# A change to a kernel

A Trainium2 kernel in raw Bass. Each change is traced through the code before it is run; then its result is given, and at the end why.

## The inputs

From the reference program:

~~~python
kernel_name = 'mk_vit_tower_d1_tok_img256_r4_f80869'
~~~

The reference program's inputs, by name, type and shape:

~~~text
x: float32 [16, 1, 224, 224]
L0_tok_W: float32 [64, 64]
L0_tok_b: float32 [64]
L0_attn_W_ih: float32 [64, 64]
L0_attn_W_hh: float32 [64, 64]
L0_attn_b_ih: float32 [64]
L0_attn_b_hh: float32 [64]
L0_ffn_gate_w: float32 [64, 16]
L0_ffn_gate_b: float32 [16]
L0_ffn_w1: float32 [16, 64, 128]
L0_ffn_b1: float32 [16, 128]
L0_ffn_w2: float32 [16, 128, 64]
L0_ffn_b2: float32 [16, 64]
L0_ffn_gamma: float32 [64]
L0_ffn_beta: float32 [64]
~~~

## The kernel

This version passes the check below. Parts that the changes do not touch are left out, as marked.

~~~python
import concourse.bass as bass
from concourse import mybir
from contextlib import ExitStack
def vit_tower_kernel(nc, x_in, tok, cell_w, cell_b, gate_w, gate_b,
                     w1, b1, w2, b2, gamma, beta, out):
    f32 = mybir.dt.float32
    f32r = mybir.dt.float32r
    i32 = mybir.dt.int32
    ALU = mybir.AluOpType
    ACT = mybir.ActivationFunctionType
    X = mybir.AxisListType.X
    D = cell_w.shape[2]
    STEPS = out.shape[0]
    P = out.shape[1]
    TILES = out.shape[2]
    TOK = P * TILES
    HALF = TOK // 2
    E = w1.shape[1]
    Q = E // 2
    F = w1.shape[2]
    K_IN = tok.shape[1] - 1
    PAIRS = (TILES + 1) // 2
    EVEN = 2 * PAIRS
    FIRST = P * PAIRS
    REST = TOK - FIRST
    EPS = 1e-5
    FAR = -1.0e30
    RING = 4
    LANES = 3
    PARTS = 4
    assert 2 * D == 128 and F == 128 and FIRST <= 512 and HALF <= 512 and EVEN * D <= 512
    assert Q % RING == 0 and (STEPS - 4) % 2 == 0
    gates_dram = nc.dram_tensor("gates_dram", (STEPS, E, EVEN * P), f32)
    h2_dram = nc.dram_tensor("h2_dram", (STEPS, P, TILES, D + 1), f32)
    ctx = ExitStack()
    with ctx:
        def sb(name, shape, dt=f32):
            return ctx.enter_context(nc.sbuf_tensor(name, shape, dt))
        def ps(name, banks):
            return ctx.enter_context(nc.psum_tensor(name, [128, 512 * banks], f32))
        def sem(name):
            return ctx.enter_context(nc.semaphore(name))
        tokt = sb("tokt", [D, K_IN + 1])
        tokw = sb("tokw", [K_IN + 1, D + 1])
# ... lines 45 to 52 left out
        b1c = sb("b1c", [F, E])
# ... lines 54 to 62 left out
        fold = sb("fold", [2 * D, D + 1])
        half_fold = sb("half_fold", [2 * D, 2, D + 1])
        cen = sb("cen", [P, TILES, D])
        sq = sb("sq", [P, LANES, TILES, D + 1])
        var = sb("var", [P, LANES, TILES])
        inv_std = sb("inv_std", [P, LANES, TILES])
        xcur = sb("xcur", [K_IN + 1, TOK])
        h1 = [sb(f"h1_{i}", [P, TILES, D + 1]) for i in range(2)]
        xn1 = sb("xn1", [P, TILES, D])
        state = sb("state", [2 * D, 2, FIRST])
# ... lines 73 to 81 left out
        gt = sb("gt", [2 * E, FIRST])
        spread = [sb(f"spread{i}", [2 * D, Q, TOK]) for i in range(2)]
        hexp = [sb(f"hexp{i}", [F, TOK]) for i in range(RING)]
# ... lines 85 to 90 left out
        pZ = [ps(f"pZ{i}", 2) for i in range(2)]
        pO = ps("pO", 2)
        pA = ps("pA", 1)
        pB = ps("pB", 1)
        class Chain:
            def __init__(self, name, stages):
                self.sem, self.stages = sem(name), stages.split()
            def wait(self, eng, step, stage):
                eng.wait_ge(self.sem, step * len(self.stages) + self.stages.index(stage) + 1)
        EMBED = Chain("embed_stage", "h1 kept square var rstd norm turned xn1t_odd xn1t")
        MIX = Chain("mix_stage", "pre hid_odd hid hid_turned h2 square var rstd x2 hi lo "
                                 "turned_a turned_b xt_a xt_b")
        GATE = Chain("gate_stage", "logits hi_part biased max1 hit1 ranked1 first1 best1 without "
                                   "max2 hit2 ranked2 first2 best2 diff exp den p1 p2 g1 g2 gates turned gt")
        CLOSE = Chain("close_stage", "turned center square var rstd norm gamma out")
        def at(t, steady, first=None, fill=None):
            slot = fill if known(t, 0) else first if known(t, 1) else None
            return steady if slot is None else slot
        embed_loaded = sem("embed_weights_loaded")
        cell_loaded = sem("cell_weights_loaded")
        gate_loaded = sem("w1_and_gate_weights_loaded")
        experts_loaded = sem("expert_weights_loaded")
        xload = sem("x_loaded")
        consts = sem("constants_set")
        rb_set = sem("rb_set")
        rank_set = sem("rank_set")
        gw_split = sem("gate_w_split")
        w1_split = sem("w1_split")
        tokw_made = sem("centred_embed_weights")
        h2_stored = sem("h2_stored")
        h2_loaded = sem("h2_loaded")
        h2b_set = sem("h2b_set")
        gt_stored = sem("gates_stored")
        spread_in = [sem(f"spread_loaded_{i}") for i in range(PARTS)]
        z_ready = sem("z_ready")
        h_ready = sem("h_ready")
        y_ready = sem("y_ready")
        p_ready = sem("product_ready")
        summed = sem("product_summed")
        stored = sem("out_stored")
        def halves(tensor):
            return tensor[:, :].rearrange("p (b c) -> p b c", b=2)[:, :, 0:HALF]
        def tiles_of(bank):
            return bank[0:P, 0:TILES * D].rearrange("p (i d) -> p i d", d=D)
        def tiles_and_mean(bank):
            return bank[0:P, 0:TILES * (D + 1)].rearrange("p (i d) -> p i d", d=D + 1)
        def over_d(ap):
            return ap.unsqueeze(2).to_broadcast([P, TILES, D])
        def over_e(ap):
            return ap.unsqueeze(2).to_broadcast([P, TILES, E])
        def over_tiles(ap, n):
            return ap.unsqueeze(1).to_broadcast([P, TILES, n])
        def known(value, bound):
            return isinstance(value, int) and value < bound
        def run(eng, body):
            body(-2, 0, mix=True, embed=True)
            body(-1, 1, gate=True, mix=True, embed=True)
            body(0, 0, experts=True, gate=True, mix=True, embed=True)
            for t in range(1, STEPS - 3, 2):
                body(t, 1, experts=True, gate=True, mix=True, embed=True, close=True)
                body(t + 1, 0, experts=True, gate=True, mix=True, embed=True, close=True)
            body(STEPS - 3, 1, experts=True, gate=True, mix=True, close=True)
            body(STEPS - 2, 0, experts=True, gate=True, close=True)
            body(STEPS - 1, 1, experts=True, close=True)
# ... lines 155 to 161 left out
        CELL_LOADED = 16 * len(cell_loads)
        GATE_LOADED = 16 * len(gate_loads)
        EXPERTS_LOADED = 16 * len(expert_loads)
        fills = [(fold[:, 0:D], -1.0 / D), (fold[:, D:D + 1], 1.0 / D), (xcur[K_IN:K_IN + 1, :], 1.0),
                 (ident[:, :], 0.0), (sq[:, :, :, D:D + 1], EPS), (nhalf[:, :], -0.5), (state[:, :, :], 0.0),
                 (gates[:, :, :], 0.0), (half_fold[:, :, :], 0.0)]
        FOLD_SET, ONES_SET, EPS_SET, STATE_SET = 4, 5, 7, 9
        RANK_SET, IDENT_SET, HALVES_SET = len(fills) + 3, len(fills) + 4, len(fills) + 6
        @block.sync
        def _(sp):
            def load_x(s):
                if not known(s, 1):
                    EMBED.wait(sp, s - 1, "h1")
                sp.dma_start(xcur[0:K_IN, :], x_in[:, bass.ds(s * TOK, TOK)]).then_inc(xload, 16)
            def keep_h2(s):
                MIX.wait(sp, s, "h2")
                sp.dma_start(h2_dram[bass.ds(s, 1), :, :, :].rearrange("s p i d -> (s p) i d"),
                             h2[:, :, :]).then_inc(h2_stored, 16)
            def fetch_h2(s):
                sp.wait_ge(h2_stored, 16 * s + 16)
                sp.dma_start(h2c[:, :, :], h2_dram[bass.ds(s, 1), :, :, :].rearrange("s p i d -> (s p) i d"))\
                    .then_inc(h2_loaded, 16)
            def spread_gates(s, par):
                GATE.wait(sp, s, "gt")
                rows = gates_dram[bass.ds(s, 1), :, :].rearrange("s e (i c) -> (s e) i c", i=PAIRS)
                for k in range(2):
                    n = TILES // 2 + 1 - k
                    sp.dma_start(rows[:, 0:n, k * P:(k + 1) * P],
                                 gt[k * E:(k + 1) * E, 0:n * P].rearrange("e (i p) -> e i p", p=P))\
                        .then_inc(gt_stored, 16)
                sp.wait_ge(gt_stored, 32 * s + 32)
                if not known(s, 2):
                    sp.wait_ge(p_ready, (s - 1) * 2 * Q)
                for part in range(PARTS):
                    for k in range(2):
                        q0, n = part * (Q // PARTS), Q // PARTS
                        src = gates_dram[bass.ds(s, 1), :, 0:TOK].rearrange("s (q k) n -> k s q n", k=2)[k]
                        sp.dma_start(spread[par][k * D:(k + 1) * D, q0:q0 + n, :],
                                     src[:, q0:q0 + n, :].to_broadcast([D, n, TOK])).then_inc(spread_in[part], 16)
            def store(s):
                CLOSE.wait(sp, s, "out")
                sp.dma_start(out[bass.ds(s, 1), :, :, :].rearrange("s p i d -> (s p) i d"), yo[:, :, :])\
                    .then_inc(stored, 16)
            def body(t, par, experts=False, gate=False, mix=False, embed=False, close=False):
                if embed and (known(t, 0) or not known(t, 1)):
                    load_x(t + 3)
                if known(t, -1):
                    for dst, src in expert_loads:
                        sp.dma_start(dst, src).then_inc(experts_loaded, 16)
                if close:
                    fetch_h2(t - 1)
                if mix:
                    keep_h2(t + 2)
                if known(t, 0) and gate:
                    load_x(t + 4)
                if gate:
                    spread_gates(t + 1, 1 - par)
                if close:
                    store(t - 1)
            load_x(0)
            for dst, src in embed_loads:
                sp.dma_start(dst, src).then_inc(embed_loaded, 16)
            for dst, src in cell_loads:
                sp.dma_start(dst, src).then_inc(cell_loaded, 16)
            for dst, src in gate_loads:
                sp.dma_start(dst, src).then_inc(gate_loaded, 16)
            run(sp, body)
            fetch_h2(STEPS - 1)
            store(STEPS - 1)
            sp.wait_ge(stored, 16 * STEPS + 16)
        @block.gpsimd
        def _(pool):
            for k, (dst, value) in enumerate(fills[:2]):
                if k:
                    pool.wait_ge(consts, k)
                nc.gpsimd.memset(dst, value).then_inc(consts, 1)
            for k in range(2):
                pool.wait_ge(consts, 2 + k)
                rows = fold[k * D:(k + 1) * D, 0:D]
                nc.gpsimd.affine_select(out=rows, in_=rows, compare_op=ALU.not_equal, fill=1.0 - 1.0 / D,
                                        base=0, pattern=[[-1, D]], channel_multiplier=1).then_inc(consts, 1)
            for k, (dst, value) in enumerate(fills[2:]):
                pool.wait_ge(consts, FOLD_SET + k)
                nc.gpsimd.memset(dst, value).then_inc(consts, 1)
            pool.wait_ge(consts, RANK_SET - 1)
            nc.gpsimd.iota(rank_i[:, :], pattern=[[-1, E]], base=E, channel_multiplier=0).then_inc(consts, 1)
            pool.wait_ge(consts, RANK_SET)
            nc.gpsimd.affine_select(out=ident[:, :], in_=ident[:, :], compare_op=ALU.not_equal, fill=1.0,
                                    base=0, pattern=[[-1, 128]], channel_multiplier=1).then_inc(consts, 1)
            for k in range(2):
                pool.wait_ge(consts, IDENT_SET + k)
                rows = slice((1 - k) * D, (2 - k) * D)
                nc.gpsimd.tensor_copy(half_fold[rows, k, :], fold[rows, :]).then_inc(consts, 1)
            pool.wait_ge(consts, HALVES_SET)
            nc.gpsimd.memset(yo[:, :, :], 0.0).then_inc(stored, 16)
            def rstd(chain, s, lane):
                chain.wait(pool, s, "var")
                nc.gpsimd.tensor_tensor(inv_std[:, lane, :], var[:, lane, :], nhalf[:, :], ALU.pow)\
                    .then_inc(chain.sem, 1)
            def add_beta(s):
                pool.wait_ge(experts_loaded, EXPERTS_LOADED)
                pool.wait_ge(h2_loaded, 16 * s + 16)
                nc.gpsimd.tensor_tensor(h2b[:, :, :], h2c[:, :, 0:D], over_tiles(bet[:, :], D), ALU.add)\
                    .then_inc(h2b_set, 1)
                pool.wait_ge(h2b_set, 2 * s + 1)
                nc.gpsimd.tensor_tensor(h2b[:, :, :], h2b[:, :, :], h2c[:, :, D:D + 1].to_broadcast([P, TILES, D]),
                                        ALU.add).then_inc(h2b_set, 1)
            def close_out(s):
                CLOSE.wait(pool, s, "norm")
                nc.gpsimd.tensor_tensor(yn[:, :, :], yn[:, :, :], over_tiles(gam[:, :], D), ALU.mult)\
                    .then_inc(CLOSE.sem, 1)
                CLOSE.wait(pool, s, "gamma")
                pool.wait_ge(h2b_set, 2 * s + 2)
                pool.wait_ge(stored, 16 * s + 16)
                nc.gpsimd.tensor_tensor(yo[:, :, :], yn[:, :, :], h2b[:, :, :], ALU.add).then_inc(CLOSE.sem, 1)
            def body(t, par, experts=False, gate=False, mix=False, embed=False, close=False):
                if close:
                    add_beta(t - 1)
                if mix:
                    rstd(MIX, t + 2, 1)
                if close:
                    rstd(CLOSE, t - 1, 2)
                if embed:
                    rstd(EMBED, t + 3, 0)
                if close:
                    close_out(t - 1)
            rstd(EMBED, 0, 0)
            run(pool, body)
            add_beta(STEPS - 1)
            rstd(CLOSE, STEPS - 1, 2)
            close_out(STEPS - 1)
        @block.scalar
        def _(act):
            def keep_h1(s, par):
                EMBED.wait(act, s, "h1")
                if not known(s, 2):
                    MIX.wait(act, s - 2, "h2")
                nc.scalar.activation(h1[par][:, :, :], tiles_and_mean(pB), ACT.Copy).then_inc(EMBED.sem, 1)
            def keep_xt(s, par):
                MIX.wait(act, s, "turned_b")
                if not known(s, 2):
                    act.wait_ge(summed, (s - 2) * Q + 1)
                nc.scalar.activation(xt[par][:, 0:FIRST], pA[:, 0:FIRST], ACT.Copy).then_inc(MIX.sem, 1)
                nc.scalar.activation(xt[par][:, FIRST:TOK], pB[:, 0:REST], ACT.Copy).then_inc(MIX.sem, 1)
            def square(chain, s, stage, lane, centred):
                chain.wait(act, s, stage)
                nc.scalar.activation(sq[:, lane, :, 0:D], centred, ACT.Square, scale=D ** -0.5).then_inc(chain.sem, 1)
            def close_center(s):
                CLOSE.wait(act, s, "turned")
                nc.scalar.activation(cen[:, :, :], tiles_of(pA), ACT.Copy).then_inc(CLOSE.sem, 1)
            def close_norm(s):
                CLOSE.wait(act, s, "rstd")
                for i in range(TILES):
                    last = nc.scalar.activation(yn[:, i, :], cen[:, i, :], ACT.Copy, scale=inv_std[:, 2, i:i + 1])
                last.then_inc(CLOSE.sem, 1)
            def keep_xn1t(s):
                EMBED.wait(act, s, "turned")
                if not known(s, 1):
                    MIX.wait(act, s - 1, "pre")
                if known(s, 1):
                    act.wait_ge(consts, STATE_SET)
                nc.scalar.activation(state[D:2 * D, 1, 0:REST], pA[D:2 * D, 0:REST], ACT.Copy).then_inc(EMBED.sem, 1)
                nc.scalar.activation(state[0:D, 0, :], pA[0:D, 0:FIRST], ACT.Copy).then_inc(EMBED.sem, 1)
            def new_hidden(s):
                MIX.wait(act, s, "pre")
                nc.scalar.activation(state[0:D, 1, 0:REST], pA[0:D, 0:REST], ACT.Tanh, bias=rb[0:D, 0:1])\
                    .then_inc(MIX.sem, 1)
                nc.scalar.activation(state[D:2 * D, 0, :], pA[D:2 * D, 0:FIRST], ACT.Tanh, bias=rb[D:2 * D, 0:1])\
                    .then_inc(MIX.sem, 1)
            def body(t, par, experts=False, gate=False, mix=False, embed=False, close=False):
                for u in range(E):
                    if experts:
                        n = t * E + u
                        act.wait_ge(z_ready, n + 1)
                        if not known(n, RING):
                            act.wait_ge(y_ready, t * E + 2 * (u // 2) - RING + 2)
                        nc.scalar.activation(hexp[u % RING][:, :].rearrange("p (b c) -> p b c", b=2),
                                             halves(pZ[u % 2]), ACT.Relu, bias=b1c[:, u:u + 1])\
                            .then_inc(h_ready, 1)
                    if gate and u == at(t, 1, first=5):
                        keep_xt(t + 1, 1 - par)
                    if gate and known(t, 0) and u == 1:
                        act.wait_ge(experts_loaded, EXPERTS_LOADED)
                    if embed and u == at(t, 5, first=9):
                        keep_h1(t + 3, 1 - par)
                    if mix and u == at(t, 2, first=6):
                        keep_xn1t(t + 2)
                    if mix and u == at(t, 3, first=7):
                        new_hidden(t + 2)
                    if gate and u == at(t, 6, first=10, fill=2):
                        GATE.wait(act, t + 1, "diff")
                        nc.scalar.activation(tv[:, 5, :], tv[:, 4, :], ACT.Exp).then_inc(GATE.sem, 1)
                    if gate and u == at(t, 10, first=13, fill=4):
                        GATE.wait(act, t + 1, "turned")
                        if not known(t, 0):
                            act.wait_ge(gt_stored, 32 * t + 32)
                        nc.scalar.activation(gt[:, :], pB[0:2 * E, 0:FIRST], ACT.Copy).then_inc(GATE.sem, 1)
                    if mix and u == at(t, 7, first=10):
                        square(MIX, t + 2, "h2", 1, h2[:, :, 0:D])
                    if close and u == 8:
                        close_center(t - 1)
                        square(CLOSE, t - 1, "center", 2, cen[:, :, :])
                    if embed and u == at(t, 9, first=11):
                        square(EMBED, t + 3, "kept", 0, h1[1 - par][:, :, 0:D])
                    if close and u == 14:
                        close_norm(t - 1)
                    if mix and u == at(t, 12, first=14):
                        MIX.wait(act, t + 2, "x2")
                        nc.scalar.activation(x2hl[:, :, 0, :], x2[:, :, :], ACT.Copy).then_inc(MIX.sem, 1)
            act.wait_ge(tokw_made, 1)
            nc.scalar.activation(tokw[:, :], pA[0:K_IN + 1, 0:D + 1], ACT.Copy).then_inc(tokw_made, 1)
            keep_h1(0, 0)
            square(EMBED, 0, "kept", 0, h1[0][:, :, 0:D])
            act.wait_ge(gate_loaded, GATE_LOADED)
            nc.scalar.activation(w1hi[:, :, :], w1f[:, :, :], ACT.Copy).then_inc(w1_split, 1)
            nc.scalar.activation(gwhl[:, 0:E], gwf[:, :], ACT.Copy).then_inc(gw_split, 1)
            act.wait_ge(rb_set, 1)
            run(act, body)
            close_center(STEPS - 1)
# ... lines 381 to 383 left out
        def _(dve):
            def norm_var(chain, s, lane):
                chain.wait(dve, s, "square")
                nc.vector.tensor_reduce(var[:, lane, :], sq[:, lane, :, :], X, ALU.add).then_inc(chain.sem, 1)
            def norm_scale(chain, s, lane, dst, centred):
                chain.wait(dve, s, "rstd")
                nc.vector.tensor_tensor(dst, centred, over_d(inv_std[:, lane, :]), ALU.mult)\
                    .then_inc(chain.sem, 1)
            def bias_logits(s):
                GATE.wait(dve, s, "logits")
                parts = pB[0:P, 0:TILES * 2 * E].rearrange("p (i k e) -> p k i e", e=E, k=2)
                nc.vector.tensor_tensor(lg[:, :, :], parts[:, 0, :, :], over_tiles(gbias[:, :], E), ALU.add)\
                    .then_inc(GATE.sem, 1)
                GATE.wait(dve, s, "hi_part")
                nc.vector.tensor_tensor(lg[:, :, :], parts[:, 1, :, :], lg[:, :, :], ALU.add).then_inc(GATE.sem, 1)
# ... lines 399 to 411 left out
            def find_first(s):
                find(s, 0)
                GATE.wait(dve, s, "best1")
                nc.vector.scalar_tensor_tensor(out=lg[:, :, :], in0=best[0][:, :, :], scalar=FAR, in1=lg[:, :, :],
                                               op0=ALU.mult, op1=ALU.add).then_inc(GATE.sem, 1)
            def find_second(s):
                find(s, 1)
                nc.vector.tensor_tensor(tv[:, 4, :], tv[:, 1, :], tv[:, 0, :], ALU.subtract).then_inc(GATE.sem, 1)
            def gate_weights(s):
                GATE.wait(dve, s, "exp")
                nc.vector.tensor_scalar(tv[:, 6, :], tv[:, 5, :], 1.0, None, ALU.add).then_inc(GATE.sem, 1)
                GATE.wait(dve, s, "den")
                nc.vector.reciprocal(tv[:, 7, :], tv[:, 6, :]).then_inc(GATE.sem, 1)
                GATE.wait(dve, s, "p1")
                nc.vector.tensor_tensor(tv[:, 8, :], tv[:, 5, :], tv[:, 7, :], ALU.mult).then_inc(GATE.sem, 1)
                GATE.wait(dve, s, "p2")
                nc.vector.tensor_tensor(best[0][:, :, :], best[0][:, :, :], over_e(tv[:, 7, :]), ALU.mult)\
                    .then_inc(GATE.sem, 1)
                nc.vector.tensor_tensor(best[1][:, :, :], best[1][:, :, :], over_e(tv[:, 8, :]), ALU.mult)\
                    .then_inc(GATE.sem, 1)
                GATE.wait(dve, s, "g2")
                nc.vector.tensor_tensor(gates[:, 0:TILES, :], best[0][:, :, :], best[1][:, :, :], ALU.add)\
                    .then_inc(GATE.sem, 1)
            def product(step, q, par):
                n = step * Q + q
                if q % (Q // PARTS) == 0:
                    dve.wait_ge(spread_in[q // (Q // PARTS)], (step + 1) * 2 * 16)
                if not known(n, RING):
                    dve.wait_ge(summed, n - RING + 1)
                for b in range(2):
                    dve.wait_ge(y_ready, 2 * n + b + 1)
                    nc.vector.scalar_tensor_tensor(
                        out=prod[q % RING][:, b * HALF:(b + 1) * HALF], in0=halves(pO)[:, b, :],
                        scalar=b2c[:, q:q + 1], in1=spread[par][:, q, b * HALF:(b + 1) * HALF],
                        op0=ALU.add, op1=ALU.mult).then_inc(p_ready, 1)
            def add(step, q, par):
                n = step * Q + q
                dve.wait_ge(p_ready, 2 * n + 2)
                if q == 0:
                    MIX.wait(dve, step, "xt_b")
                    sofar = xt[par][:, :].bitcast(f32)
                else:
                    dve.wait_ge(summed, n)
                    sofar = acc[par][:, :]
                nc.vector.tensor_tensor(acc[par][:, :], sofar, prod[q % RING][:, :], ALU.add).then_inc(summed, 1)
            def body(t, par, experts=False, gate=False, mix=False, embed=False, close=False):
                g, s, a, c = t + 1, t + 2, t + 3, t - 1
                for u in range(E):
                    if experts and u % 2 == 1:
                        if u > 1:
                            product(t, u // 2 - 1, par)
                        elif not known(t, 1):
                            product(t - 1, Q - 1, 1 - par)
                        if u > 3:
                            add(t, u // 2 - 2, par)
                        elif not known(t, 1):
                            add(t - 1, Q - 2 + u // 2, 1 - par)
                    if mix and u == at(t, 0, first=4):
                        norm_scale(EMBED, s, 0, xn1[:, :, :], h1[par][:, :, 0:D])
                    if known(t, -1) and u == 1:
                        dve.wait_ge(w1_split, 1)
                        nc.vector.tensor_tensor(w1lo[:, :, :], w1f[:, :, :], w1hi[:, :, :].bitcast(f32), ALU.subtract)\
                            .then_inc(w1_split, 1)
                        dve.wait_ge(gw_split, 1)
                        nc.vector.tensor_tensor(gwhl[:, E:2 * E], gwf[:, :], gwhl[:, 0:E].bitcast(f32), ALU.subtract)\
                            .then_inc(gw_split, 1)
                    if gate and u == at(t, 3, first=7):
                        bias_logits(g)
                        find_first(g)
                    if gate and known(t, 0) and u == 4:
                        find_second(g)
                        gate_weights(g)
                    if mix and u == at(t, 5, first=9):
                        MIX.wait(dve, s, "hid_turned")
                        if not known(s, 1):
                            dve.wait_ge(h2_stored, 16 * s)
                        nc.vector.tensor_tensor(h2[:, :, :], tiles_and_mean(pA), h1[par][:, :, :], ALU.add)\
                            .then_inc(MIX.sem, 1)
                    if gate and not known(t, 0) and u == at(t, 5, first=9):
                        find_second(g)
                    if gate and not known(t, 0) and u == at(t, 7, first=11):
                        gate_weights(g)
                    if mix and u == at(t, 9, first=11):
                        norm_var(MIX, s, 1)
                    if close and u == 10:
                        norm_var(CLOSE, c, 2)
                    if embed and u == at(t, 11, first=12, fill=15):
                        norm_var(EMBED, a, 0)
                    if mix and u == at(t, 12, first=13):
                        norm_scale(MIX, s, 1, x2[:, :, :], h2[:, :, 0:D])
                    if mix and u == at(t, 14, first=15):
                        MIX.wait(dve, s, "hi")
                        nc.vector.tensor_tensor(x2hl[:, :, 1, :], x2[:, :, :], x2hl[:, :, 0, :].bitcast(f32),
                                                ALU.subtract).then_inc(MIX.sem, 1)
            dve.wait_ge(consts, EPS_SET)
            norm_var(EMBED, 0, 0)
            dve.wait_ge(cell_loaded, CELL_LOADED)
# ... lines 509 to 520 left out
        def _(pe):
            pe.wait_ge(embed_loaded, 16 * len(embed_loads))
            pe.wait_ge(consts, FOLD_SET)
            nc.tensor.matmul(pA[0:K_IN + 1, 0:D + 1], tokt[:, :], fold[0:D, :], start=True, stop=True)\
                .then_inc(tokw_made, 1)
            pe.wait_ge(consts, ONES_SET)
            pe.wait_ge(tokw_made, 2)
            def embed_in(s):
                pe.wait_ge(xload, 16 * s + 16)
                if not known(s, 2):
                    GATE.wait(pe, s - 2, "gt" if known(s, 3) else "biased")
                elif not known(s, 1):
                    EMBED.wait(pe, s - 1, "xn1t")
                for i in range(TILES):
                    last = nc.tensor.matmul(tiles_and_mean(pB)[:, i, :], xcur[:, i * P:(i + 1) * P], tokw[:, :],
                                            start=True, stop=True)
                last.then_inc(EMBED.sem, 1)
            def embed_turn(s):
                EMBED.wait(pe, s, "norm")
                if not known(s, 1):
                    MIX.wait(pe, s - 1, "xt_b")
                for i in range(PAIRS):
                    n = min(2, TILES - 2 * i)
                    last = nc.tensor.transpose(pA[0:n * D, i * P:(i + 1) * P],
                                               xn1[:, 2 * i:2 * i + n, :].rearrange("p a d -> p (a d)"),
                                               ident[0:P, 0:P])
                last.then_inc(EMBED.sem, 1)
            def recur(s):
                EMBED.wait(pe, s, "xn1t")
                nc.tensor.matmul(pA[D:2 * D, 0:FIRST], cell[:, 0, :], state[:, 0, :], start=True, stop=True)
                nc.tensor.matmul(pA[0:D, 0:REST], cell[:, 1, :], state[:, 1, 0:REST], start=True, stop=True)\
                    .then_inc(MIX.sem, 1)
            def hidden_turn(s):
                MIX.wait(pe, s, "hid")
                for i in range(TILES):
                    last = nc.tensor.matmul(tiles_and_mean(pA)[:, i, :],
                                            state[:, i % 2, (i // 2) * P:(i // 2 + 1) * P], half_fold[:, i % 2, :],
                                            start=True, stop=True)
                last.then_inc(MIX.sem, 1)
            def x2_turn(s):
                MIX.wait(pe, s, "lo")
                if not known(s, 1):
                    GATE.wait(pe, s - 1, "gt")
                if not known(s, 3):
                    CLOSE.wait(pe, s - 3, "center")
                for bank, first, end in ((pA, 0, PAIRS), (pB, PAIRS, TILES)):
                    for i in range(first, end):
                        last = nc.tensor.transpose(bank[:, (i - first) * P:(i - first + 1) * P],
                                                   x2hl[:, i, :, :].bitcast(f32).rearrange("p a d -> p (a d)"),
                                                   ident[0:P, 0:P])
                    last.then_inc(MIX.sem, 1)
            def logits(s, par):
                MIX.wait(pe, s, "xt_b")
                if known(s, 1):
                    pe.wait_ge(gw_split, 2)
                for i in range(TILES):
                    last = nc.tensor.matmul(pB[0:P, i * 2 * E:(i + 1) * 2 * E], xt[par][:, i * P:(i + 1) * P],
                                            gwhl[:, :], start=True, stop=True)
                last.then_inc(GATE.sem, 1)
            def gates_turn(s, embed):
                GATE.wait(pe, s, "gates")
                if embed:
                    EMBED.wait(pe, s + 2, "kept")
                for i in range(PAIRS):
                    last = nc.tensor.transpose(pB[0:2 * E, i * P:(i + 1) * P],
                                               gates[:, 2 * i:2 * i + 2, :].rearrange("p a e -> p (a e)"),
                                               ident[0:P, 0:P])
                last.then_inc(GATE.sem, 1)
            def first_layer(t, e, par):
                n = t * E + e
                if e == 0:
                    MIX.wait(pe, t, "xt_b")
                if known(n, 1):
                    pe.wait_ge(w1_split, 2)
                if not known(n, 2):
                    pe.wait_ge(h_ready, n - 1)
                for b in range(2):
                    for k, w in enumerate((w1hi, w1lo)):
                        last = nc.tensor.matmul(halves(pZ[e % 2])[:, b, :], w[:, e, :],
                                                xt[par][:, b * HALF:(b + 1) * HALF], start=(k == 0), stop=(k == 1))
                last.then_inc(z_ready, 1)
            def second_layer(t, q):
                n = t * Q + q
                pe.wait_ge(h_ready, 2 * n + 2)
                for b in range(2):
                    if not known(n, 1):
                        pe.wait_ge(p_ready, 2 * n - 1 + b)
                    for k in range(2):
                        e = 2 * q + k
                        last = nc.tensor.matmul(halves(pO)[k * D:(k + 1) * D, b, :], w2s[:, e, :],
                                                hexp[e % RING][:, b * HALF:(b + 1) * HALF], start=True, stop=True)
                    last.then_inc(y_ready, 1)
            def sum_turn(s, par, mix=False):
                pe.wait_ge(summed, s * Q + Q)
                if mix:
                    MIX.wait(pe, s + 3, "h2")
                if not known(s, 1):
                    CLOSE.wait(pe, s - 1, "out")
                for i in range(TILES):
                    last = nc.tensor.matmul(tiles_of(pA)[:, i, :], acc[par][:, i * P:(i + 1) * P], fold[:, 0:D],
                                            start=True, stop=True)
                last.then_inc(CLOSE.sem, 1)
            def body(t, par, experts=False, gate=False, mix=False, embed=False, close=False):
                for u in range(E):
                    if experts:
                        first_layer(t, u, par)
                    if gate and u == at(t, 3, first=7, fill=2):
                        logits(t + 1, 1 - par)
                    if mix and u == at(t, 3, first=7):
                        recur(t + 2)
                    if gate and u == at(t, 10, first=13, fill=4):
                        gates_turn(t + 1, embed and not known(t, 0))
                    if experts and u % 2 == 1:
                        if u > 1:
                            second_layer(t, u // 2 - 1)
                        elif not known(t, 1):
                            second_layer(t - 1, Q - 1)
                    if mix and u == at(t, 5, first=9):
                        hidden_turn(t + 2)
                    if embed and u == at(t, 5, first=9):
                        embed_in(t + 3)
                    if close and u == 7:
                        sum_turn(t - 1, 1 - par, mix)
                    if gate and u == at(t, 1, first=5):
                        x2_turn(t + 1)
                    if mix and u == at(t, 2, first=6):
                        embed_turn(t + 2)
            embed_in(0)
            pe.wait_ge(consts, HALVES_SET)
            pe.wait_ge(cell_loaded, CELL_LOADED)
            run(pe, body)
            second_layer(STEPS - 1, Q - 1)
            sum_turn(STEPS - 1, (STEPS - 1) % 2)
def kernel(**inputs):
# ... lines 655 to 664 left out
    def a(name):
        return np.asarray(inputs["L0_" + name])
# ... lines 667 to 669 left out
    arrays = {
        "x_in": x, "tok": np.concatenate([a("tok_W"), a("tok_b")[:, None]], 1),
        "cell_w": np.stack([np.concatenate([w_ih, w_hh]), np.concatenate([w_hh, w_ih])], 1),
        "cell_b": np.tile(np.stack([a("attn_b_ih"), a("attn_b_hh")], 1), (2, 1)),
        "gate_w": np.tile(a("ffn_gate_w"), (2, 1)), "gate_b": a("ffn_gate_b"),
# ... lines 675 to 679 left out
    args = [nc.dram_tensor(k, v.shape, mb.dt.from_np(v.dtype), kind="ExternalInput").ap() for k, v in arrays.items()]
    out = nc.dram_tensor("out", (steps, p, tiles, d), mb.dt.float32, kind="ExternalOutput").ap()
# ... lines 682 to 685 left out
~~~

## The check

Each version is built for the chip and then run in the instruction-level simulator with its race detector on. The run must end, and the outputs must be finite and agree with the reference within bounds. A version can fail by a data race, a semaphore race, a deadlock, NaN or inf, wrong values, a read of memory that it has not written, or a refusal by the build. The simulator fills memory that was never written with NaN and refuses most reads of bytes that still belong to an earlier tile.

## Change 1, to the kernel above

~~~diff
--- before.py
+++ after.py
@@ -66,7 +66,7 @@
         sq = sb("sq", [P, LANES, TILES, D + 1])
         var = sb("var", [P, LANES, TILES])
         inv_std = sb("inv_std", [P, LANES, TILES])
-        xcur = sb("xcur", [K_IN + 1, TOK])
+        xcur = [sb(f"xcur{i}", [K_IN + 1, TOK]) for i in range(2)]
         h1 = [sb(f"h1_{i}", [P, TILES, D + 1]) for i in range(2)]
         xn1 = sb("xn1", [P, TILES, D])
         state = sb("state", [2 * D, 2, FIRST])
@@ -162,17 +162,18 @@
         CELL_LOADED = 16 * len(cell_loads)
         GATE_LOADED = 16 * len(gate_loads)
         EXPERTS_LOADED = 16 * len(expert_loads)
-        fills = [(fold[:, 0:D], -1.0 / D), (fold[:, D:D + 1], 1.0 / D), (xcur[K_IN:K_IN + 1, :], 1.0),
+        fills = [(fold[:, 0:D], -1.0 / D), (fold[:, D:D + 1], 1.0 / D), (xcur[0][K_IN:K_IN + 1, :], 1.0),
+                 (xcur[1][K_IN:K_IN + 1, :], 1.0),
                  (ident[:, :], 0.0), (sq[:, :, :, D:D + 1], EPS), (nhalf[:, :], -0.5), (state[:, :, :], 0.0),
                  (gates[:, :, :], 0.0), (half_fold[:, :, :], 0.0)]
-        FOLD_SET, ONES_SET, EPS_SET, STATE_SET = 4, 5, 7, 9
+        FOLD_SET, ONES_SET, EPS_SET, STATE_SET = 4, 6, 8, 10
         RANK_SET, IDENT_SET, HALVES_SET = len(fills) + 3, len(fills) + 4, len(fills) + 6
         @block.sync
         def _(sp):
             def load_x(s):
-                if not known(s, 1):
-                    EMBED.wait(sp, s - 1, "h1")
-                sp.dma_start(xcur[0:K_IN, :], x_in[:, bass.ds(s * TOK, TOK)]).then_inc(xload, 16)
+                if not known(s, 2):
+                    EMBED.wait(sp, s - 2, "h1")
+                sp.dma_start(xcur[s % 2][0:K_IN, :], x_in[:, bass.ds(s * TOK, TOK)]).then_inc(xload, 16)
             def keep_h2(s):
                 MIX.wait(sp, s, "h2")
                 sp.dma_start(h2_dram[bass.ds(s, 1), :, :, :].rearrange("s p i d -> (s p) i d"),
@@ -203,18 +204,18 @@
                 sp.dma_start(out[bass.ds(s, 1), :, :, :].rearrange("s p i d -> (s p) i d"), yo[:, :, :])\
                     .then_inc(stored, 16)
             def body(t, par, experts=False, gate=False, mix=False, embed=False, close=False):
-                if embed and (known(t, 0) or not known(t, 1)):
-                    load_x(t + 3)
+                if embed and known(t + 4, STEPS):
+                    load_x(t + 4)
                 if known(t, -1):
                     for dst, src in expert_loads:
                         sp.dma_start(dst, src).then_inc(experts_loaded, 16)
                 if close:
                     fetch_h2(t - 1)
+                if gate and known(t, 0):
+                    spread_gates(t + 1, 1 - par)
                 if mix:
                     keep_h2(t + 2)
-                if known(t, 0) and gate:
-                    load_x(t + 4)
-                if gate:
+                if gate and not known(t, 0):
                     spread_gates(t + 1, 1 - par)
                 if close:
                     store(t - 1)
@@ -223,6 +224,7 @@
                 sp.dma_start(dst, src).then_inc(embed_loaded, 16)
             for dst, src in cell_loads:
                 sp.dma_start(dst, src).then_inc(cell_loaded, 16)
+            load_x(1)
             for dst, src in gate_loads:
                 sp.dma_start(dst, src).then_inc(gate_loaded, 16)
             run(sp, body)
@@ -277,11 +279,13 @@
             def body(t, par, experts=False, gate=False, mix=False, embed=False, close=False):
                 if close:
                     add_beta(t - 1)
+                if known(t, 0) and gate:
+                    rstd(EMBED, t + 3, 0)
                 if mix:
                     rstd(MIX, t + 2, 1)
                 if close:
                     rstd(CLOSE, t - 1, 2)
-                if embed:
+                if embed and not (known(t, 0) and gate):
                     rstd(EMBED, t + 3, 0)
                 if close:
                     close_out(t - 1)
@@ -328,44 +332,48 @@
                     .then_inc(MIX.sem, 1)
                 nc.scalar.activation(state[D:2 * D, 0, :], pA[D:2 * D, 0:FIRST], ACT.Tanh, bias=rb[D:2 * D, 0:1])\
                     .then_inc(MIX.sem, 1)
+            def relu(t, u):
+                n = t * E + u
+                act.wait_ge(z_ready, n + 1)
+                if known(n, 1):
+                    act.wait_ge(experts_loaded, EXPERTS_LOADED)
+                if not known(n, RING):
+                    act.wait_ge(y_ready, t * E + 2 * (u // 2) - RING + 2)
+                nc.scalar.activation(hexp[u % RING][:, :].rearrange("p (b c) -> p b c", b=2),
+                                     halves(pZ[u % 2]), ACT.Relu, bias=b1c[:, u:u + 1]).then_inc(h_ready, 1)
             def body(t, par, experts=False, gate=False, mix=False, embed=False, close=False):
                 for u in range(E):
-                    if experts:
-                        n = t * E + u
-                        act.wait_ge(z_ready, n + 1)
-                        if not known(n, RING):
-                            act.wait_ge(y_ready, t * E + 2 * (u // 2) - RING + 2)
-                        nc.scalar.activation(hexp[u % RING][:, :].rearrange("p (b c) -> p b c", b=2),
-                                             halves(pZ[u % 2]), ACT.Relu, bias=b1c[:, u:u + 1])\
-                            .then_inc(h_ready, 1)
-                    if gate and u == at(t, 1, first=5):
+                    if experts and not (known(t, 1) and u < 2):
+                        relu(t, u)
+                    if gate and known(t, 0) and u == 8:
+                        relu(0, 0)
+                        relu(0, 1)
+                    if gate and u == at(t, 1, first=3):
                         keep_xt(t + 1, 1 - par)
-                    if gate and known(t, 0) and u == 1:
-                        act.wait_ge(experts_loaded, EXPERTS_LOADED)
-                    if embed and u == at(t, 5, first=9):
+                    if embed and u == at(t, 7, first=9, fill=2 if gate else 7):
                         keep_h1(t + 3, 1 - par)
-                    if mix and u == at(t, 2, first=6):
+                    if mix and u == at(t, 3, first=5):
                         keep_xn1t(t + 2)
-                    if mix and u == at(t, 3, first=7):
+                    if mix and u == at(t, 5, first=7, fill=6):
                         new_hidden(t + 2)
-                    if gate and u == at(t, 6, first=10, fill=2):
+                    if gate and u == at(t, 6, first=8, fill=5):
                         GATE.wait(act, t + 1, "diff")
                         nc.scalar.activation(tv[:, 5, :], tv[:, 4, :], ACT.Exp).then_inc(GATE.sem, 1)
-                    if gate and u == at(t, 10, first=13, fill=4):
+                    if gate and u == at(t, 10, first=12, fill=6):
                         GATE.wait(act, t + 1, "turned")
                         if not known(t, 0):
                             act.wait_ge(gt_stored, 32 * t + 32)
                         nc.scalar.activation(gt[:, :], pB[0:2 * E, 0:FIRST], ACT.Copy).then_inc(GATE.sem, 1)
-                    if mix and u == at(t, 7, first=10):
+                    if mix and u == at(t, 9, first=11):
                         square(MIX, t + 2, "h2", 1, h2[:, :, 0:D])
-                    if close and u == 8:
+                    if close and u == 10:
                         close_center(t - 1)
                         square(CLOSE, t - 1, "center", 2, cen[:, :, :])
-                    if embed and u == at(t, 9, first=11):
+                    if embed and u == at(t, 11, first=12, fill=4 if gate else None):
                         square(EMBED, t + 3, "kept", 0, h1[1 - par][:, :, 0:D])
-                    if close and u == 14:
+                    if close and u == 15:
                         close_norm(t - 1)
-                    if mix and u == at(t, 12, first=14):
+                    if mix and u == 14:
                         MIX.wait(act, t + 2, "x2")
                         nc.scalar.activation(x2hl[:, :, 0, :], x2[:, :, :], ACT.Copy).then_inc(MIX.sem, 1)
             act.wait_ge(tokw_made, 1)
@@ -466,7 +474,7 @@
                             add(t, u // 2 - 2, par)
                         elif not known(t, 1):
                             add(t - 1, Q - 2 + u // 2, 1 - par)
-                    if mix and u == at(t, 0, first=4):
+                    if mix and u == at(t, 0, first=2):
                         norm_scale(EMBED, s, 0, xn1[:, :, :], h1[par][:, :, 0:D])
                     if known(t, -1) and u == 1:
                         dve.wait_ge(w1_split, 1)
@@ -475,31 +483,31 @@
                         dve.wait_ge(gw_split, 1)
                         nc.vector.tensor_tensor(gwhl[:, E:2 * E], gwf[:, :], gwhl[:, 0:E].bitcast(f32), ALU.subtract)\
                             .then_inc(gw_split, 1)
-                    if gate and u == at(t, 3, first=7):
+                    if gate and u == at(t, 3, first=5):
                         bias_logits(g)
                         find_first(g)
                     if gate and known(t, 0) and u == 4:
                         find_second(g)
                         gate_weights(g)
-                    if mix and u == at(t, 5, first=9):
+                    if mix and u == at(t, 7, first=9):
                         MIX.wait(dve, s, "hid_turned")
                         if not known(s, 1):
                             dve.wait_ge(h2_stored, 16 * s)
                         nc.vector.tensor_tensor(h2[:, :, :], tiles_and_mean(pA), h1[par][:, :, :], ALU.add)\
                             .then_inc(MIX.sem, 1)
-                    if gate and not known(t, 0) and u == at(t, 5, first=9):
+                    if gate and not known(t, 0) and u == at(t, 5, first=7):
                         find_second(g)
-                    if gate and not known(t, 0) and u == at(t, 7, first=11):
+                    if gate and not known(t, 0) and u == at(t, 7, first=9):
                         gate_weights(g)
-                    if mix and u == at(t, 9, first=11):
+                    if mix and u == 11:
                         norm_var(MIX, s, 1)
-                    if close and u == 10:
+                    if close and u == 12:
                         norm_var(CLOSE, c, 2)
-                    if embed and u == at(t, 11, first=12, fill=15):
+                    if embed and u == at(t, 13, fill=6 if gate else 15):
                         norm_var(EMBED, a, 0)
-                    if mix and u == at(t, 12, first=13):
+                    if mix and u == 13:
                         norm_scale(MIX, s, 1, x2[:, :, :], h2[:, :, 0:D])
-                    if mix and u == at(t, 14, first=15):
+                    if mix and u == 15:
                         MIX.wait(dve, s, "hi")
                         nc.vector.tensor_tensor(x2hl[:, :, 1, :], x2[:, :, :], x2hl[:, :, 0, :].bitcast(f32),
                                                 ALU.subtract).then_inc(MIX.sem, 1)
@@ -528,11 +536,11 @@
             def embed_in(s):
                 pe.wait_ge(xload, 16 * s + 16)
                 if not known(s, 2):
-                    GATE.wait(pe, s - 2, "gt" if known(s, 3) else "biased")
+                    GATE.wait(pe, s - 2, "biased")
                 elif not known(s, 1):
                     EMBED.wait(pe, s - 1, "xn1t")
                 for i in range(TILES):
-                    last = nc.tensor.matmul(tiles_and_mean(pB)[:, i, :], xcur[:, i * P:(i + 1) * P], tokw[:, :],
+                    last = nc.tensor.matmul(tiles_and_mean(pB)[:, i, :], xcur[s % 2][:, i * P:(i + 1) * P], tokw[:, :],
                                             start=True, stop=True)
                 last.then_inc(EMBED.sem, 1)
             def embed_turn(s):
@@ -622,29 +630,35 @@
                 last.then_inc(CLOSE.sem, 1)
             def body(t, par, experts=False, gate=False, mix=False, embed=False, close=False):
                 for u in range(E):
-                    if experts:
+                    if experts and not (known(t, 1) and u < 2):
                         first_layer(t, u, par)
-                    if gate and u == at(t, 3, first=7, fill=2):
+                    if gate and known(t, 0) and u == 3:
                         logits(t + 1, 1 - par)
-                    if mix and u == at(t, 3, first=7):
+                        embed_in(t + 3)
+                    if mix and u == at(t, 3, first=5):
+                        embed_turn(t + 2)
+                    if gate and not known(t, 0) and u == at(t, 3, first=5):
+                        logits(t + 1, 1 - par)
+                    if mix and u == at(t, 5, first=7):
                         recur(t + 2)
-                    if gate and u == at(t, 10, first=13, fill=4):
-                        gates_turn(t + 1, embed and not known(t, 0))
+                    if gate and u == at(t, 10, first=12, fill=5):
+                        gates_turn(t + 1, embed)
+                    if gate and known(t, 0) and u == 6:
+                        first_layer(0, 0, 1 - par)
+                        first_layer(0, 1, 1 - par)
                     if experts and u % 2 == 1:
                         if u > 1:
                             second_layer(t, u // 2 - 1)
                         elif not known(t, 1):
                             second_layer(t - 1, Q - 1)
-                    if mix and u == at(t, 5, first=9):
+                    if mix and u == at(t, 7, first=9):
                         hidden_turn(t + 2)
-                    if embed and u == at(t, 5, first=9):
+                    if embed and u == at(t, 7, first=9) and not (known(t, 0) and gate):
                         embed_in(t + 3)
-                    if close and u == 7:
+                    if close and u == 9:
                         sum_turn(t - 1, 1 - par, mix)
-                    if gate and u == at(t, 1, first=5):
+                    if gate and u == at(t, 1, first=3):
                         x2_turn(t + 1)
-                    if mix and u == at(t, 2, first=6):
-                        embed_turn(t + 2)
             embed_in(0)
             pe.wait_ge(consts, HALVES_SET)
             pe.wait_ge(cell_loaded, CELL_LOADED)
~~~

### Trace

1. The hunks in order.
 - `xcur` becomes two SBUF buffers. Growth is one `[K_IN + 1, TOK]` buffer.
 - `fills` gains one entry. `ONES_SET, EPS_SET, STATE_SET` become 6, 8, 10, and `load_x(s)` waits `EMBED` "h1" of `s - 2`.
 - SP: `load_x(t + 4)` in each embed body, `load_x(1)` in the prelude, and `spread_gates(0)` before `keep_h2(1)` in trip t = -1.
 - Pool: `rstd(EMBED, 2, 0)` moves ahead of `rstd(MIX, 1, 1)` in t = -1.
 - ACT: `relu` helper, relus of experts 0 and 1 of step 0 moved to t = -1, and new slots for the copies and squares.
 - DVE: new slots for the norms, `h2` and the gate parts.
 - PE: `embed_in` waits "biased" for all s >= 2 and reads `xcur[s % 2]`. In t = -1 it follows `logits(0)` at u = 3. `embed_turn` moves to u = 3, 5. `recur`, `hidden_turn`, `sum_turn`, `x2_turn` and `gates_turn` are shifted. Banks pA, pB, pZ; semaphores `EMBED`, `MIX`, `GATE`, `z_ready`, `h_ready`.

2. Constant counts. Fill 1 gives 1, fill 2 gives 2, and the two `affine_select`s give 4 = FOLD_SET. The later fills give 5 and 6 for the ones rows, 7 for `ident`, 8 for `sq`, 9 for `nhalf`, 10 for `state`. The constants 6, 8 and 10 match, and `RANK_SET` derives from `len(fills)`. Both ones rows are set before `pe.wait_ge(consts, ONES_SET)` passes.

3. Loads. The prelude issues s = 0 and 1. Trips t = -2, -1, 0 give 2, 3, 4. The last embed trip, t = STEPS - 4, gives `known(STEPS, STEPS)` false, so step STEPS - 1 is the last one loaded. Slot reuse: load 2 waits `EMBED` "h1" of 0, which is the end of the matmuls that read `xcur[0]`. Overwriting is therefore ordered.

4. Does `xload` stay sound? `embed_in(0)` waits for 16 while load 1 may already be in flight on the same semaphore. The Trainium skill's DMA page warns that two DMAs in flight sharing one semaphore can fill each other's counts, so a wait for 16 need not mean that load 0 landed. Formerly load 1 waited for "h1" of 0, and that wait has gone. This is a possible weakness on the chip. Whether the race detector follows single engine increments is not shown. The `spread_in` semaphores are shared between steps too; `spread_gates(s)` waits for "gt" of `s`, for its own stores and for products of step `s - 2`. It stays open as a possible class C fault.

5. The `EMBED` chain has 9 stages: h1 1, kept 2, square 3, var 4, rstd 5, norm 6, turned 7, xn1t_odd 8, xn1t 9. `wait` uses `step * len(self.stages) + self.stages.index(stage) + 1`, a threshold on one semaphore. Every stage of step s must therefore be counted before "h1" of step s + 1 can be met. Step 1 spans 10 to 18, and "h1" of step 2 is 19.

6. Trip t = -2 (mix, embed, no gate). PE: u = 3 `embed_turn(0)`, u = 5 `recur(0)`, u = 7 `hidden_turn(0)` and `embed_in(1)`. ACT: u = 3 `keep_xn1t(0)`, since `at` returns the steady slot when `fill` is None. Then u = 6 `new_hidden(0)`, u = 7 `keep_h1(1)`, u = 11 the square of step 1. DVE: var of step 1 at u = 15. Pool: rstd. The count reaches 9 for step 0, then 14 for step 1 up to rstd. "h1" of 1 needs 10, and `embed_in(1)` comes after `EMBED.wait(pe, s - 1, "xn1t")` = 9. This trip runs in chain order.

7. Trip t = -1, PE. u = 1: `x2_turn(0)`. u = 3: `logits(0)`, `embed_in(2)`, then `embed_turn(1)`. `embed_in(2)` waits `GATE` "biased" of 0. DVE issues `norm_scale(EMBED, 1)` at u = 0, ahead of `bias_logits(0)` at u = 3. Its own increment gives 15. The matmuls of `embed_in(2)` then raise `EMBED` to 16, although step 1's "turned" has not been issued. `embed_turn(1)` waits for 15 and for `xt_b` of 0, which ACT gives at u = 1. It raises the count to 17.

8. Trip t = -1, ACT. u = 1: `keep_xt(0, 0)`. u = 2: `at(t, 7, first=9, fill=2 if gate else 7)` is 2, so `keep_h1(2, 0)` runs, with `EMBED.wait(act, s, "h1")`, threshold 2 * 9 + 0 + 1 = 19. u = 3: `at(t, 3, first=5)` is 3, so `keep_xn1t(1)` follows. Its two activations are the increments "xn1t_odd" and "xn1t" of step 1.

9. Can anything else supply the missing counts? Available: 9 from step 0, six from step 1 (h1, kept, square, var, rstd, norm), one from `embed_in(2)` and one from `embed_turn(1)`. The total is 17. Pool's `rstd(EMBED, 2, 0)` waits "var" of 2, which is 22. DVE's `norm_var(EMBED, 2, 0)` waits "square" of 2, which is 21. Every further `EMBED` increment comes later or depends on ACT. ACT needs 19 and holds the missing two behind that very wait, since its sequencer takes its program in order.

10. What stops with it. PE goes on to `recur(1)`, which waits "xn1t" of 1 = 18, and blocks at 17. DVE passes `find_first(0)` and `find_second(0)`, then `gate_weights(0)` blocks on "exp", which ACT issues at u = 5. SP waits for "gt" of 0 in `spread_gates(0)`. Pool waits for 22. All five streams are stuck, and no timing avoids it. The earlier order, with `embed_turn` and `keep_xn1t` of step 1 ahead of `embed_in` and `keep_h1` of step 2, kept the chain counts in order.

11. Remaining places, briefly. In steady trips PE issues `embed_turn(t + 2)` at u = 3 and `embed_in(t + 3)` at u = 7. ACT has `keep_xn1t` at 3 and `keep_h1` at 7, so chain order holds. pB: `embed_in(t + 3)` follows "biased" of t + 1, and `gates_turn` waits "kept". pA: `recur` follows "xn1t", and `sum_turn` follows "h2" of t + 2. The moved relu waits `EXPERTS_LOADED` before it reads `b1c`. The left-out DVE prelude lines belong to another engine and precede its body; the two missing increments are ACT's printed activations.

12. Weighing. The `xload` overlap is possible and depends on the detector. The `EMBED` inversion in t = -1 is certain on every schedule: ACT waits for 19 while at most 17 can arrive. The forecast is a hang in the second fill trip.

Verdict before the run: it deadlocks (chance of passing: 3 in 100).

### Result

The version failed with a semaphore race.

~~~text
SemaphoreRace: PE (I-4074) waits for semaphore $108 x_loaded >= 48, which can be met by SP (I-62) (incremented it to 48) and also by SP (I-71) (incremented it to 64): on hardware the wait may pass after either.
~~~

## Trying a fix

Step 4 saw the shared semaphore, though it tested only embed_in(0): embed_in(2) waits x_loaded >= 48 after load 2, while load 3, issued on "h1" of 1, reaches 64 on that semaphore. Each xcur slot needs its own. Steps 7 to 10 also found the EMBED inversion, repaired here by reordering.

~~~diff
--- before.py
+++ after.py
@@ -111,5 +111,5 @@
         gate_loaded = sem("w1_and_gate_weights_loaded")
         experts_loaded = sem("expert_weights_loaded")
-        xload = sem("x_loaded")
+        xload = [sem(f"x_loaded_{i}") for i in range(2)]
         consts = sem("constants_set")
         rb_set = sem("rb_set")
@@ -174,5 +174,5 @@
                 if not known(s, 2):
                     EMBED.wait(sp, s - 2, "h1")
-                sp.dma_start(xcur[s % 2][0:K_IN, :], x_in[:, bass.ds(s * TOK, TOK)]).then_inc(xload, 16)
+                sp.dma_start(xcur[s % 2][0:K_IN, :], x_in[:, bass.ds(s * TOK, TOK)]).then_inc(xload[s % 2], 16)
             def keep_h2(s):
                 MIX.wait(sp, s, "h2")
@@ -351,5 +351,5 @@
                     if gate and u == at(t, 1, first=3):
                         keep_xt(t + 1, 1 - par)
-                    if embed and u == at(t, 7, first=9, fill=2 if gate else 7):
+                    if embed and u == at(t, 7, first=9, fill=4 if gate else 7):
                         keep_h1(t + 3, 1 - par)
                     if mix and u == at(t, 3, first=5):
@@ -535,8 +535,8 @@
             pe.wait_ge(tokw_made, 2)
             def embed_in(s):
-                pe.wait_ge(xload, 16 * s + 16)
+                pe.wait_ge(xload[s % 2], 16 * (s // 2) + 16)
                 if not known(s, 2):
                     GATE.wait(pe, s - 2, "biased")
-                elif not known(s, 1):
+                if not known(s, 1):
                     EMBED.wait(pe, s - 1, "xn1t")
                 for i in range(TILES):
@@ -633,9 +633,9 @@
                     if experts and not (known(t, 1) and u < 2):
                         first_layer(t, u, par)
+                    if mix and u == at(t, 3, first=5):
+                        embed_turn(t + 2)
                     if gate and known(t, 0) and u == 3:
                         logits(t + 1, 1 - par)
                         embed_in(t + 3)
-                    if mix and u == at(t, 3, first=5):
-                        embed_turn(t + 2)
                     if gate and not known(t, 0) and u == at(t, 3, first=5):
                         logits(t + 1, 1 - par)
~~~

Load s + 2 waits for "h1" of s, which follows the wait of embed_in(s) on the same slot's semaphore, so no early increment remains. In trip t = -1 embed_turn(1) gives 16, keep_xn1t(1) gives 17 and 18, and only then embed_in(2) gives 19 for keep_h1(2) at u = 4. The left risks are one more semaphore and the spread_in counts, whose lines were already in the passing kernel. Chance of passing: 83 in 100.

The patched version passed the check.

The message shows the load race; the hang rests on the trace. The pass covers the two repairs together: no run made one alone, and the patched version was not run on a chip. The patch cures the load race and the hang. It gives up `keep_h1(2)` at u = 2 and lets `embed_in(2)` wait for "xn1t" of step 1; from step 3 on that wait repeats an order already there. `spread_in` is left as it was.

## Why change 1 failed

The rule that decides the case: an increment that a wait did not count is safe when it is ordered after the wait, or after the increments that the wait counted. The next load had neither order. The Trainium skill's DMA page gives the chip's side: the completions of one DMA come engine by engine and can fill the count of another on the same semaphore.

The original kernel's `EMBED.wait(sp, s - 1, "h1")` put load s behind the matmuls that had waited for load s - 1, so only one load was open.

The hang has its own rule. A `Chain` keeps all stages of all steps on one count, so the increments of step s must come before "h1" of step s + 1, and no engine may wait for that stage ahead of an increment of step s that it still owes.

On a chip `embed_in(2)` could read stale bytes of `xcur[0]` (not run).

The trace in hindsight. Step 4 saw the removed wait and the shared semaphore, but tested only `embed_in(0)` and its 16, then left the matter open over what the detector follows. Carrying the same sum to loads 2 and 3 gives the values in the message. Whether the wait for 32 in `embed_in(1)` was open too is not shown; load 2 waits only for "h1" of 0. Why the message names neither the wait for 16 nor that for 32 is not shown.

Step 12 then ranked a certain hang above the race, without asking which of the two would be met first. PE reaches the wait for 48 at u = 3 of t = -1, before its block in `recur(1)`.

The hang's count recomputes: 9 + 6 + 1 + 1 = 17 against 19. No run shows it, since the first stopped at the race and the patched version reorders the stages. Step 4's aside on `spread_in` concerns lines that the patched version keeps; its pass does not settle them for a chip.

To carry over. When double buffering relaxes a load's wait from s - 1 to s - 2, check for every consumer threshold whether the next load on the same semaphore can be in flight before the awaited one has landed. Place such a race against a later hang by the order in which the waiting engine reaches them.
